# A change to a kernel

A Trainium2 kernel in raw Bass. Each change is traced through the code before it is run; then its result is given, and at the end why.

## The inputs

From the reference program:

~~~python
kernel_name = 'mk_xattn_seq_d1_seqx_r4_860e7f'
~~~

The reference program's inputs, by name, type and shape:

~~~text
x: float32 [8, 256, 320]
ctx_2048: float32 [8, 120, 512]
fside_Bx4x4_0: float32 [8, 4, 4]
L0_xattn_w_q: float32 [320, 320]
L0_xattn_w_k: float32 [512, 320]
L0_xattn_w_v: float32 [512, 320]
L0_xattn_w_k_ip: float32 [512, 320]
L0_xattn_w_v_ip: float32 [512, 320]
L0_xattn_w_out: float32 [320, 320]
L0_xattn_b_out: float32 [320]
~~~

## The kernel

This version passes the check below. Parts that the changes do not touch are left out, as marked.

~~~python
import itertools
from contextlib import ExitStack
import concourse.bass as bass
from concourse import mybir
F32 = mybir.dt.float32
F32R = mybir.dt.float32r
ALU = mybir.AluOpType
ACT = mybir.ActivationFunctionType
X = mybir.AxisListType.X
P = 128
B, S, D, C = 8, 256, 320, 512
H, DH = 20, 16
TEXT, IP = 112, 8
KEYS = TEXT + IP
BOX = IP // 2
GRID = 16
PAIRS = H // 2
QT = S // P
CC = C // P
XC = 3
DP = XC * P
GROUP = 4
GROUPS = H // GROUP
HPC = P // DH
SCALE = float(DH) ** -0.5
NEG = -10000.0 / SCALE
STACK = 3 * 32
SHIFT = 4
XG = 0
YG = XG + 1
SECOND = YG + QT
LOWER = SECOND + 1
SHIFT_ROWS = LOWER + 1
SMALL = SHIFT_ROWS + 2
IDENT = SMALL
SUM_COLS = IDENT + P
BLOCK = SUM_COLS + 3 * 32
CONSTS = BLOCK + DP
def constants():
# ... lines 40 to 55 left out
    for j in range(XC):
        d = np.arange(P)
        own = d // DH if j < 2 else d // 32
        c[:, BLOCK + j * P:BLOCK + (j + 1) * P] = head[:, None] == own[None, :]
    return c
def build(nc, xT, x, ctxT, ctx_ipT, bbox, wq, wk, wv, wk_ip, wv_ip, w_out, b_out, consts, out):
    ctx = ExitStack()
    with ctx:
        def sb(name, shape, dt=F32):
            return ctx.enter_context(nc.sbuf_tensor(name, shape, dt))
        def sem(name):
            return ctx.enter_context(nc.semaphore(name))
        k_dram = nc.dram_tensor("k_dram", (2, PAIRS, 2, DH, B, KEYS), F32, kind="Internal").ap()
        vip_dram = nc.dram_tensor("vip_dram", (IP, B, DP), F32, kind="Internal").ap()
        q_dram = nc.dram_tensor("q_dram", (2, 2, DP // 32, 32, S), F32, kind="Internal").ap()
        con = sb("con", [P, CONSTS])
        ident = con[:, IDENT:IDENT + P]
        raw = sb("raw", [P, PAIRS * 2 * S + B * D])
        w_raw = raw[:, 0:2 * CC * DP].rearrange("p (s j n) -> p s j n", s=2, j=CC)
# ... lines 75 to 95 left out
        half_keys = [slice(half * B // 2 * TEXT, (half + 1) * B // 2 * TEXT) for half in range(2)]
        box = sb("box", [P, B, BOX, 4])
        in_x = sb("in_x", [P, B, BOX])
        inside = sb("inside", [P, QT, B, BOX])
# ... lines 100 to 129 left out
        bank = [ctx.enter_context(nc.psum_tensor(f"bank{i}", [P, 512], F32)) for i in range(8)]
# ... lines 131 to 139 left out
        con_in, bias_in = sem("con_in"), sem("bias_in")
        x_in, xres_in, grid_in, box_in = (sem(n) for n in ("x_in", "xres_in", "grid_in", "box_in"))
        vr_in = [sem(f"vr_in{k}") for k in range(2)]
        ks_in, qs_in = ([sem(f"{n}{part}") for part in range(2)] for n in ("ks_in", "qs_in"))
        high, low, late_high = (sem(n) for n in ("high", "low", "late_high"))
        wv_low, vip_low, wo_low = (sem(n) for n in ("wv_low", "vip_low", "wo_low"))
        ctx_in = sem("ctx_in")
        zeroed, ones_set, mask_ready, mask_step = (sem(n) for n in ("zeroed", "ones_set", "mask_ready", "mask_step"))
        k_ready, kh_done, kl_done, k_stored = (sem(n) for n in ("k_ready", "kh_done", "kl_done", "k_stored"))
        vipn_ready, vipn_done, vipn_stored = (sem(n) for n in ("vipn_ready", "vipn_done", "vipn_stored"))
# ... lines 150 to 159 left out
        b_ready, p_done, z_ready, oz_ready = (sem(n) for n in ("b_ready", "p_done", "z_ready", "oz_ready"))
# ... lines 161 to 167 left out
        FIRST_SPLIT = len(splits)
        splits.append((kip_in, 32, cip_h[:], cip_l[:], cip_raw[:]))
        splits.append((kip_in, 32, wkip_h[:], wkip_l[:], w_raw[:, 1]))
        KIP_SPLIT = len(splits)
        splits.append((wq_in, 16, wq_h[:], wq_l[:], wq_raw[:]))
        Q_SPLIT = len(splits)
        splits.append((ctx_in, 16, *(t[:, :, half_keys[1]] for t in (ctx_h, ctx_l, ctx_raw))))
        K_SPLIT = len(splits)
        wo_raw, wvip_raw = w_raw[:, 0, 0:XC, 0:D], w_raw[:, 1]
        wvip_h, wvip_l = wkip_h, wkip_l
        EARLY = 6
        pair_parts = (slice(0, EARLY), slice(EARLY, PAIRS))
        whole = slice(0, PAIRS)
        def loads(c, part):
            return c + 1 if part == 0 or c == 0 else c
        late_splits = [(wv_in, wv_h[:], wv_l[:], wv_raw[:]), (vip_w_in, wvip_h[:], wvip_l[:], wvip_raw),
                       (wo_in, wo_h[:], wo_l[:], wo_raw)]
        def chunk_heads(c):
            if c < 2:
                return [(j, 4 * c + j, ab, ab) for ab in range(2) for j in range(4)]
            return [(j, 8 + j // 2, j % 2, 2) for j in range(4)]
        def exists(b):
            return not isinstance(b, int) or 0 <= b < B
        def b_banks(b):
            return b_bank if exists(b + 1) else b_bank + a_bank
        def sums_apart(b, c):
            return not exists(b + 1) and c > 0
        def sums(b, k, c):
            return a_bank[c - 1][:, 0:S] if sums_apart(b, c) else oz_bank[(k + c) % 2][:, S:2 * S]
        def ip_bank(b, k, part):
            return oz_bank[(k + part) % 2] if exists(b + 2) else spare[part]
        def every_step(engine, step):
            for b in range(B):
                step(b, b % 2)
        block = ctx.enter_context(nc.Block())
        @block.sync
        def _(sp):
            for j in range(CC):
                sp.dma_start(w_raw[:, 0, j, :], wk[:, j, :]).then_inc(wk_ctx_in[j], 16)
                sp.dma_start(ctx_raw[:, j, half_keys[0]], ctxT[:, j, half_keys[0]]).then_inc(wk_ctx_in[j], 16)
            sp.dma_start(con[:, 0:SMALL], consts[:, 0:SMALL]).then_inc(grid_in, 16)
            sp.dma_start(box[:].rearrange("p b m c -> p (b m c)"), bbox.partition_broadcast(P)).then_inc(box_in, 16)
            sp.dma_start(cip_raw[:], ctx_ipT).then_inc(kip_in, 16)
            sp.dma_start(w_raw[:, 1], wk_ip).then_inc(kip_in, 16)
            sp.dma_start(x_raw[:], xT[0]).then_inc(x_in, 16)
            sp.dma_start(wq_raw[:], wq).then_inc(wq_in, 16)
            sp.dma_start(ctx_raw[:, :, half_keys[1]], ctxT[:, :, half_keys[1]]).then_inc(ctx_in, 16)
            sp.dma_start(wv_raw[:], wv).then_inc(wv_in, 16)
            sp.dma_start(con[:, SMALL:], consts[:, SMALL:]).then_inc(con_in, 16)
            sp.wait_ge(high, KIP_SPLIT)
            sp.wait_ge(low, KIP_SPLIT)
            sp.dma_start(wvip_raw, wv_ip).then_inc(vip_w_in, 16)
            sp.dma_start(wo_raw, w_out).then_inc(wo_in, 16)
            sp.dma_start(bias[:], b_out.partition_broadcast(P)).then_inc(bias_in, 16)
            def keys(c, k, blk, part):
                pairs = whole if c == 1 else pair_parts[part]
                for ab in range(2):
                    r = 32 * blk + DH * ab
                    sp.dma_start(ks[k][r:r + DH, pairs, ab, :].bitcast(F32),
                                 k_dram[blk % 2, pairs, ab, :, c, :].rearrange("p d n -> d p n")).then_inc(ks_in[part], 16)
            def store_queries(c, k):
                if c >= 2:
                    for part in range(2):
                        sp.wait_ge(qs_in[part], 16 * 3 * loads(c - 2, part))
                for part, (done, tile) in enumerate(((qh_done, q_h), (ql_done, q_l))):
                    sp.wait_ge(done, 2 * (c + 1))
                    sp.dma_start(q_dram[k, part].rearrange("(m j) r n -> (j r) m n", m=XC),
                                 tile[:].bitcast(F32)).then_inc(q_stored, 16)
            def queries(c, k, part):
                sp.wait_ge(q_stored, 16 * 2 * (c + 1))
                pairs = whole if c == 1 else pair_parts[part]
                for blk, low_half in enumerate((0, 0, 1)):
                    sp.dma_start(qs[k][32 * blk:32 * blk + 32, pairs, :].bitcast(F32),
                                 q_dram[k, low_half, pairs].rearrange("a r n -> r a n")).then_inc(qs_in[part], 16)
            def shifts(c, k):
                for r, done, rows in ((STACK, sh_done, shift_h), (STACK + 2, sl_done, shift_l)):
                    sp.wait_ge(done, c + 1)
                    sp.dma_start(qs[k][r:r + 2, :, :].bitcast(F32), rows.bitcast(F32)).then_inc(shift_in, 16)
            def store(b):
                sp.wait_ge(y_done, QT * (b + 1))
                sp.dma_start(out[b].rearrange("(t p) d -> p t d", p=P), y[:]).then_inc(y_stored, 16)
            def residual(b):
                if not (isinstance(b, int) and b == 0):
                    sp.wait_ge(xb_done, b)
                sp.dma_start(x_res[:], x[b].rearrange("(t p) d -> p t d", p=P)).then_inc(xres_in, 16)
            def load_x(c):
                sp.wait_ge(xl_done, c)
                sp.wait_ge(xh_done, c)
                sp.dma_start(x_raw[:], xT[c]).then_inc(x_in, 16)
            def load_vr(c, k):
                if c > 1:
                    sp.wait_ge(vm_done, c - 1)
                sp.dma_start(vr[k][:], vip_dram[:, c].unsqueeze(0).to_broadcast([2 * HPC, IP, DP])).then_inc(vr_in[k], 16)
# ... lines 261 to 325 left out
        def _(pe):
            def three(out_ap, products, start=True, stop=True):
                for n, (lhsT, rhs) in enumerate(products):
                    mm = pe.matmul(out_ap, lhsT, rhs, start=start and n == 0, stop=stop and n == len(products) - 1)
                return mm
            def image_keys():
                pe.wait_ge(high, KIP_SPLIT)
                pe.wait_ge(low, KIP_SPLIT)
                for m in range(XC):
                    mm = three(ip_key_bank[:, 64 * m:64 * m + 64],
                               [(w[:, j, m * P:(m + 1) * P], t[:, j, 0:B * IP]) for j in range(CC)
                                for w, t in ((wkip_h, cip_h), (wkip_h, cip_l), (wkip_l, cip_h))])
                mm.then_inc(k_ready, 1)
            def project_k(half):
                for j in range(CC):
                    if half == 0:
                        pe.wait_ge(high, 2 * j + 2)
                        pe.wait_ge(low, 2 * j + 2)
                    for m in range(XC):
                        w_hi, w_lo = (w[:, j, m * P:(m + 1) * P] for w in (wk_h, wk_l))
                        n = half_keys[half]
                        mm = three(bank[2 * m + half][:, 0:448],
                                   [(w_hi, ctx_h[:, j, n]), (w_hi, ctx_l[:, j, n]), (w_lo, ctx_h[:, j, n])],
                                   start=j == 0, stop=j == CC - 1)
                        if j == CC - 1:
                            mm.then_inc(k_ready, 1)
            def image_values():
                pe.wait_ge(late_high, 2)
                pe.wait_ge(vip_low, 1)
                three(spare[1][:, 0:DP],
                      [(t[:, j, :], w[:, j, :]) for j in range(CC)
                       for t, w in ((cip_h, wvip_h), (cip_h, wvip_l), (cip_l, wvip_h))]).then_inc(vipn_ready, 1)
# ... lines 358 to 368 left out
            def project_v(b):
                if b >= 4:
                    pe.wait_ge(va_done, b - 3)
                n = slice(b * TEXT, (b + 1) * TEXT)
                three(v_bank[b % 4][0:TEXT, 0:D],
                      [(t[:, j, n], w[:, j, :]) for j in range(CC)
                       for t, w in ((ctx_h, wv_h), (ctx_h, wv_l), (ctx_l, wv_h))]).then_inc(va_ready, 1)
            def a_free(c, n):
                if n in (0, EARLY):
                    pe.wait_ge(qs_in[n // EARLY], 16 * 3 * loads(c, n // EARLY))
                    pe.wait_ge(ks_in[n // EARLY], 16 * 6 * loads(c, n // EARLY))
                if n >= 2 or not (isinstance(c, int) and c == 0):
                    pe.wait_ge(a_used, 2 * GROUPS * c + n - 1)
            def mul_a(k, n):
                t, g = n % QT, n // QT
                for p in range(2):
                    mm = pe.matmul(a_bank[n % 2][:, 2 * KEYS * p:2 * KEYS * (p + 1)],
                                   qs[k][0:STACK, 2 * g + p, t * P:(t + 1) * P],
                                   ks[k][0:STACK, 2 * g + p, :, :].rearrange("p a n -> p (a n)"),
                                   start=True, stop=True)
                mm.then_inc(a_ready, 1)
            def score_a(c, k, n):
                a_free(c, n)
                mul_a(k, n)
            def transpose_max(c):
                pe.wait_ge(a_used, 2 * GROUPS * c + 2 * GROUPS - 1)
                pe.wait_ge(a_max, 2 * GROUPS * (c + 1))
                for t in range(QT):
                    mm = pe.transpose(max_bank[0:H, t * P:(t + 1) * P], negmax[:, t].rearrange("p a n -> p (a n)"), ident)
                mm.then_inc(shift_ready, 1)
            def b_free(b, p):
                if p == 0:
                    pe.wait_ge(shift_in, 32 * (b + 1))
                    pe.wait_ge(ones_set, 4 if b else 2)
                banks = b_banks(b)
                if p >= len(banks):
                    pe.wait_ge(p_done, PAIRS * b + p + 1 - len(banks))
                elif p < 2 and not (isinstance(b, int) and b == 0):
                    pe.wait_ge(p_done, PAIRS * b + p - 1)
            def mul_b(b, k, p):
                banks = b_banks(b)
                for ab in range(2):
                    mm = pe.matmul(banks[p % len(banks)][0:TEXT, S * ab:S * ab + S],
                                   ks[k][0:STACK + SHIFT, p, ab, 0:TEXT],
                                   qs[k][0:STACK + SHIFT, p, :], start=True, stop=True)
                mm.then_inc(b_ready, 1)
            def score_b(b, k, p):
                b_free(b, p)
                mul_b(b, k, p)
            def transpose_ip(b, k, part):
                if part == 0:
                    pe.wait_ge(con_in, 16)
                    pe.wait_ge(ipp_done, b + 1)
                for c in (2,) if part == 0 else (0, 1):
                    for t in range(QT):
                        at = S * (c % 2) + t * P
                        mm = pe.transpose(ip_bank(b, k, part)[0:HPC * IP, at:at + P],
                                          ipp[:, t, HPC * c:HPC * (c + 1), :].rearrange("p h n -> p (h n)"), ident)
                mm.then_inc(ipt_ready, 1)
            def image_out(b, part):
                if part == 0:
                    pe.wait_ge(pih_done, 2 * (b + 1))
                    pe.wait_ge(pil_done, 2 * (b + 1))
                    pe.wait_ge(vip_done, b + 1)
                for c in (0, 1) if part == 0 else (2,):
                    cols = slice(c * P, (c + 1) * P)
                    mm = three(spare[1 - part][:, S * (c % 2):S * (c % 2) + S],
                               [(w[:, cols], pip[:, c, :]) for w in (vip_h, vip_l)])
                mm.then_inc(oip_ready, 1)
            def text_out(b, k, c):
                pe.wait_ge(p_done, PAIRS * b + (4, 8, 10)[c])
                if c == 0:
                    pe.wait_ge(v_done, b + 1)
                if c < 2 and exists(b + 2):
                    pe.wait_ge(pil_done, 2 * b + c + 1)
                if c == 2 or not (isinstance(b, int) and b == 0):
                    pe.wait_ge(ot_done, XC * b + c - 1)
                heads = chunk_heads(c)
                for n, (j, p, ab, _) in enumerate(heads):
                    mm = pe.matmul(oz_bank[(k + c) % 2][32 * j:32 * j + 32, 0:S], v[k][:, 2 * p + ab, :],
                                   probs[:, p, S * ab:S * ab + S],
                                   start=n < 4, stop=n >= len(heads) - 4, skip_group_check=True)
                if sums_apart(b, c):
                    mm.then_inc(oz_ready, 1)
            def text_sums(b, k, c):
                apart = sums_apart(b, c)
                if apart:
                    pe.wait_ge(p_done, PAIRS * b + (4, 8, 10)[c])
                heads = chunk_heads(c)
                for n, (j, p, ab, cols) in enumerate(heads):
                    mm = pe.matmul(sums(b, k, c)[32 * j:32 * j + 32, :],
                                   con[0:TEXT, SUM_COLS + 32 * cols:SUM_COLS + 32 * cols + 32],
                                   probs[:, p, S * ab:S * ab + S],
                                   start=apart and n < 4, stop=n >= len(heads) - 4, skip_group_check=True)
                mm.then_inc(z_ready if apart else oz_ready, 1)
            def project_out(b, t, chunks=range(XC)):
                q = slice(t * P, (t + 1) * P)
                for j in chunks:
                    if t == 0:
                        pe.wait_ge(onh_done, XC * b + j + 1)
                        pe.wait_ge(onl_done, XC * b + j + 1)
                    prods = (((on_h, wo_h), (on_h, wo_l), (on_l, wo_h)) if j < XC - 1 else
                             ((on_l, wo_h), (on_l, wo_l)))
                    mm = three(spare[t][:, 0:D], [(o[:, j, q], w[:, j, :]) for o, w in prods],
                               start=j == 0, stop=j == XC - 1)
                if j == XC - 1:
                    mm.then_inc(out_ready, 1)
            def step(b, k):
# ... lines 477 to 483 left out
                def more_a(n):
                    for _ in range(n):
                        score_a(c, 1 - k, a.pop(0))
                def both(p):
                    n = a.pop(0)
                    a_free(c, n)
                    b_free(b, p)
                    mul_a(1 - k, n)
                    mul_b(b, k, p)
                if not exists(b - 1):
# ... lines 494 to 499 left out
                    for p in range(4):
                        score_b(b, k, p)
                else:
                    score_b(b, k, 0)
                    if exists(b + 2):
                        pe.wait_ge(ot_done, XC * b)
                    else:
                        pe.wait_ge(y_done, QT * (b - 1))
                        pe.wait_ge(sl_done, c)
# ... lines 509 to 515 left out
                    elif exists(c):
                        score_b(b, k, 1)
                        more_a(2)
                        transpose_ip(b, k, 0)
                        transpose_ip(b, k, 1)
                        both(2)
                        both(3)
                    else:
                        for p in (1, 2, 3):
                            score_b(b, k, p)
                        transpose_ip(b, k, 0)
                        transpose_ip(b, k, 1)
                if not exists(c):
                    last_step(b, k)
                    return
                both(4)
                text_out(b, k, 0)
                both(5)
                text_sums(b, k, 0)
                both(6)
                if exists(b + 2):
                    pe.wait_ge(ql_done, 2 * (b + 3))
                image_out(b, 0)
                both(7)
                image_out(b, 1)
                both(8)
                both(9)
                if exists(b - 1):
                    pe.wait_ge(oi_done, 2 * b + 2)
                    project_out(b - 1, 0)
                transpose_max(c)
                if exists(b - 1):
                    project_out(b - 1, 1)
                for chunk in (1, 2):
                    text_out(b, k, chunk)
                    text_sums(b, k, chunk)
            def last_step(b, k):
                score_b(b, k, 4)
                score_b(b, k, 5)
                text_out(b, k, 0)
                score_b(b, k, 6)
                score_b(b, k, 7)
                text_sums(b, k, 0)
                score_b(b, k, 8)
                pe.wait_ge(pil_done, 2 * (b + 1))
                project_out(b - 1, 0)
                score_b(b, k, 9)
                project_out(b - 1, 1)
                text_sums(b, k, 1)
                pe.wait_ge(y_done, QT * b)
                image_out(b, 0)
                image_out(b, 1)
                text_out(b, k, 1)
                text_sums(b, k, 2)
                text_out(b, k, 2)
            project_k(0)
            image_keys()
            pe.wait_ge(high, Q_SPLIT)
            pe.wait_ge(low, Q_SPLIT)
            project_q(0)
            pe.wait_ge(high, K_SPLIT)
            pe.wait_ge(low, K_SPLIT)
            pe.wait_ge(kl_done, 4)
            project_k(1)
            pe.wait_ge(ql_done, 2)
            image_values()
            pe.wait_ge(late_high, 1)
            pe.wait_ge(wv_low, 1)
            pe.wait_ge(kl_done, 7)
            project_v(0)
            score_a(0, 0, 0)
            score_a(0, 0, 1)
            pe.wait_ge(vipn_done, 1)
            project_q(1)
            for n in range(2, 2 * GROUPS):
                score_a(0, 0, n)
                if n % 2 and n < 9:
                    project_v((n - 1) // 2)
            project_v(4)
            pe.wait_ge(ql_done, 4)
            transpose_max(0)
            for b in range(5, B):
                project_v(b)
            pe.wait_ge(va_done, B)
            pe.wait_ge(late_high, 3)
            pe.wait_ge(wo_low, 1)
            every_step(pe, step)
            pe.wait_ge(oi_done, 2 * B)
            for j in range(XC):
                for t in range(QT):
                    project_out(B - 1, t, [j])
        @block.scalar
        def _(act):
            copy = nc.scalar.copy
            nc.scalar.preload_act_table_set("natural_log_exp_and_others")
            def split(n):
                loaded, count, hi, _, raw = splits[n]
                act.wait_ge(loaded, count)
                copy(hi, raw).then_inc(high, 1)
            def split_x(c):
                act.wait_ge(x_in, 16 * (c + 1))
                copy(x_h[:, 0:2, :], x_raw[:, 0:2, :])
                nc.scalar.mul(x_h[:, 2, :], x_raw[:, 2, :], con[:, LOWER:LOWER + 1]).then_inc(xh_done, 1)
            def high_keys(m, half):
                n = XC * half + half + m + 1
                act.wait_ge(k_ready, n)
                copy(kc_h[m][:, 4 * half:4 * half + 4, 0:TEXT],
                     bank[2 * m + half][:, 0:448].rearrange("p (b n) -> p b n", b=4)).then_inc(kh_done, 1)
            def high_image_keys():
                act.wait_ge(k_ready, XC + 1)
                for m in range(XC):
                    ins = copy(kc_h[m][:, :, TEXT:KEYS],
                               ip_key_bank[:, 64 * m:64 * m + 64].rearrange("p (n b) -> p b n", b=B))
                ins.then_inc(kh_done, 1)
            def late_split(n):
                loaded, hi, _, raw = late_splits[n]
                act.wait_ge(loaded, 16)
                copy(hi, raw).then_inc(late_high, 1)
            for n in range(KIP_SPLIT):
                split(n)
            act.wait_ge(grid_in, 16)
            split_x(0)
            split(Q_SPLIT - 1)
            def high_q(c, part):
                act.wait_ge(q_ready, 2 * c + part + 1)
                if part == 0 and not (isinstance(c, int) and c == 0):
                    act.wait_ge(q_stored, 32 * c)
                if part == 0:
                    copy(q_h[:, 0:2, :], spare[0][:].rearrange("p (m n) -> p m n", m=2)).then_inc(qh_done, 1)
                else:
                    copy(q_h[:, 2, :], spare[1][:, 0:S]).then_inc(qh_done, 1)
            def values(c, k):
                if not (isinstance(c, int) and c < 2):
                    act.wait_ge(oz_ready, XC * (c - 1))
                src = v_all[:, c]
                copy(v[k][:, 0:16:2, 0:DH], src[:, 0:16:2, :])
                copy(v[k][:, 1:16:2, DH:32], src[:, 1:16:2, :])
                copy(v[k][:, 16:H, 0:DH], src[:, 16:H, :])
                copy(v[k][:, 16:H, DH:32], src[:, 16:H, :]).then_inc(v_done, 1)
            def high_shift(c):
                act.wait_ge(shift_ready, c + 1)
                if c:
                    act.wait_ge(shift_in, 32 * c)
                copy(shift_h, max_bank[0:H, 0:S]).then_inc(sh_done, 1)
            def image_exp(c):
                act.wait_ge(ipd_done, c + 1)
                if not (isinstance(c, int) and c == 0):
                    act.wait_ge(ipp_done, c)
                nc.scalar.activation(ipe[:], ipd[:], ACT.Exp, scale=SCALE).then_inc(ipe_done, 1)
            def probabilities(b, p):
                act.wait_ge(b_ready, PAIRS * b + p + 1)
                if p in (0, 4, 8) and not (isinstance(b, int) and b == 0):
                    act.wait_ge(oz_ready, XC * (b - 1) + p // 4 + 1)
                nc.scalar.activation(probs[:, p, :], b_banks(b)[p % len(b_banks(b))][0:TEXT, :], ACT.Exp,
                                     scale=SCALE).then_inc(p_done, 1)
            def high_ip(b, k, part):
                act.wait_ge(ipt_ready, 2 * b + part + 1)
                if part == 0:
                    if not (isinstance(b, int) and b == 0):
                        act.wait_ge(oip_ready, 2 * b)
                    copy(pip[0:64, 2, :], ip_bank(b, k, 0)[0:64, 0:S]).then_inc(pih_done, 1)
                else:
                    copy(pip[0:64, 0:2, :],
                         ip_bank(b, k, 1)[0:64, :].rearrange("p (m n) -> p m n", m=2)).then_inc(pih_done, 1)
            def image_part(b, part):
                act.wait_ge(oip_ready, 2 * b + part + 1)
                if part == 0:
                    if not (isinstance(b, int) and b == 0):
                        act.wait_ge(on_done, XC * b)
                    copy(oi[:, 0:2, :], spare[1][:].rearrange("p (m n) -> p m n", m=2)).then_inc(oi_done, 1)
                else:
                    copy(oi[:, 2, :], spare[0][:, 0:S]).then_inc(oi_done, 1)
            def high_out(b, c):
                act.wait_ge(on_done, XC * b + c + 1)
                if c == 0 and not (isinstance(b, int) and b == 0):
                    act.wait_ge(out_ready, QT * b)
                if c < 2:
                    copy(on_h[:, c, :], on[:, c, :]).then_inc(onh_done, 1)
                else:
                    nc.scalar.mul(on_h[:, c, :], on[:, c, :], con[:, SECOND:SECOND + 1]).then_inc(onh_done, 1)
            def seed(b, k, c):
                turn = (k + c) % 2
                if sums_apart(b, c):
                    act.wait_ge(z_ready, c)
                else:
                    act.wait_ge(oz_ready, XC * b + c + 1)
                if isinstance(b, int) and b == 0 and c == 0:
                    act.wait_ge(k_stored, 16 * 8)
                if c == 2 or not (isinstance(b, int) and b == 0):
                    act.wait_ge(ot_done, XC * b + c - 1)
                nc.scalar.activation(log_z[:, turn, :], sums(b, k, c), ACT.Ln).then_inc(log_done, 1)
                act.wait_ge(log_done, XC * b + c + 1)
                nc.scalar.activation(rz[:, turn, :], log_z[:, turn, :], ACT.Exp, scale=-1.0).then_inc(seed_done, 1)
            def step(b, k):
                c = b + 1
# ... lines 711 to 732 left out
                if exists(b + 3):
                    act.wait_ge(q_ready, 2 * (b + 3))
                    split_x(b + 3)
                probabilities(b, 4)
                values(c, 1 - k)
                probabilities(b, 5)
                seed(b, k, 0)
                probabilities(b, 6)
                image_part(b, 0)
                probabilities(b, 7)
                image_part(b, 1)
                probabilities(b, 8)
                probabilities(b, 9)
                high_shift(c)
                image_exp(c)
                seed(b, k, 1)
                high_out(b, 0)
                seed(b, k, 2)
            def last_step(b, k):
                probabilities(b, 2)
                probabilities(b, 3)
                high_out(b - 1, 1)
                high_ip(b, k, 0)
                high_ip(b, k, 1)
                high_out(b - 1, 2)
                probabilities(b, 4)
                probabilities(b, 5)
                probabilities(b, 6)
                seed(b, k, 0)
                probabilities(b, 7)
                probabilities(b, 8)
                probabilities(b, 9)
                seed(b, k, 1)
                image_part(b, 0)
                image_part(b, 1)
                seed(b, k, 2)
                for chunk in range(XC):
                    high_out(b, chunk)
            def copy_v(b):
                act.wait_ge(va_ready, b + 1)
                copy(v_all[:, b], v_bank[b % 4][0:TEXT, 0:D].rearrange("p (h d) -> p h d", h=H)).then_inc(va_done, 1)
            for m in range(XC):
                high_keys(m, 0)
            split(K_SPLIT - 1)
            high_image_keys()
            late_split(0)
            high_q(0, 0)
            high_q(0, 1)
            late_split(1)
            split_x(1)
            for m in range(XC):
                high_keys(m, 1)
            late_split(2)
            act.wait_ge(vipn_ready, 1)
            copy(vipn[:], spare[1][0:B * IP, 0:DP]).then_inc(vipn_done, 1)
            copy_v(0)
            high_q(1, 0)
            high_q(1, 1)
            act.wait_ge(q_ready, 4)
            split_x(2)
            for b in range(1, 5):
                copy_v(b)
            high_shift(0)
            image_exp(0)
# ... lines 797 to 803 left out
        def _(dve):
            sub = lambda o, a, b: nc.vector.tensor_tensor(o, a, b, ALU.subtract)
            def split(n):
                _, _, hi, lo, raw = splits[n]
                dve.wait_ge(high, n + 1)
                sub(lo, raw, hi).then_inc(low, 1)
            def low_keys(m, half):
                n = XC * half + half + m + 1
                b4 = slice(4 * half, 4 * half + 4)
                dve.wait_ge(kh_done, n)
                sub(kc_l[m][:, b4, 0:TEXT], bank[2 * m + half][:, 0:448].rearrange("p (b n) -> p b n", b=4),
                    kc_h[m][:, b4, 0:TEXT]).then_inc(kl_done, 1)
            def low_image_keys():
                dve.wait_ge(kh_done, XC + 1)
                for m in range(XC):
                    ins = sub(kc_l[m][:, :, TEXT:KEYS], ip_key_bank[:, 64 * m:64 * m + 64].rearrange("p (n b) -> p b n", b=B),
                              kc_h[m][:, :, TEXT:KEYS])
                ins.then_inc(kl_done, 1)
            dve_steps = itertools.count(1)
            def box_mask():
                def chained(ins):
                    ins.then_inc(mask_step, 1)
                    dve.wait_ge(mask_step, next(dve_steps))
                dve.wait_ge(grid_in, 16)
                dve.wait_ge(box_in, 16)
                xg = con[:, XG:XG + 1]
                chained(nc.vector.tensor_scalar(in_x[:], box[:, :, :, 0], xg, None, ALU.is_le))
                chained(nc.vector.scalar_tensor_tensor(in_x[:], box[:, :, :, 2], xg, in_x[:], ALU.is_ge, ALU.mult))
                for t in range(QT):
                    yg = con[:, YG + t:YG + t + 1]
                    o = inside[:, t]
                    chained(nc.vector.scalar_tensor_tensor(o, box[:, :, :, 1], yg, in_x[:], ALU.is_le, ALU.mult))
                    chained(nc.vector.scalar_tensor_tensor(o, box[:, :, :, 3], yg, o, ALU.is_ge, ALU.mult))
                chained(nc.vector.tensor_reduce(some[:], inside[:], X, ALU.max))
                nc.vector.tensor_scalar(mask[:, :, :, 0:BOX], some[:].unsqueeze(3).to_broadcast([P, QT, B, BOX]),
                                        NEG, None, ALU.mult)
                nc.vector.tensor_scalar(mask[:, :, :, BOX:IP], inside[:], -NEG, NEG, ALU.mult, ALU.add).then_inc(mask_ready, 1)
            for n in range(KIP_SPLIT):
                if n == FIRST_SPLIT:
                    box_mask()
                split(n)
            split(Q_SPLIT - 1)
            for m in range(XC):
                low_keys(m, 0)
            low_image_keys()
            split(K_SPLIT - 1)
            def low_q(c, part):
                dve.wait_ge(qh_done, 2 * c + part + 1)
                if part == 0:
                    sub(q_l[:, 0:2, :], spare[0][:].rearrange("p (m n) -> p m n", m=2), q_h[:, 0:2, :]).then_inc(ql_done, 1)
                else:
                    sub(q_l[:, 2, :], spare[1][:, 0:S], q_h[:, 2, :]).then_inc(ql_done, 1)
            low_q(0, 0)
            low_q(0, 1)
            dve.wait_ge(late_high, 1)
            sub(wv_l[:], wv_raw[:], wv_h[:]).then_inc(wv_low, 1)
            def read_a(c, n):
                t, g = n % QT, n // QT
                heads = slice(GROUP * g, GROUP * (g + 1))
                dve.wait_ge(a_ready, 2 * GROUPS * c + n + 1)
                if n == 0 and not (isinstance(c, int) and c == 0):
                    dve.wait_ge(shift_ready, c)
                    dve.wait_ge(ipd_done, c)
                s = a_bank[n % 2][:, 0:GROUP * KEYS].rearrange("p (h n) -> p h n", h=GROUP)
                nc.vector.tensor_reduce(negmax[:, t, :, 2 * g:2 * g + 2].rearrange("p a q -> p q a"),
                                        s[:, :, 0:TEXT].rearrange("p (q a) n -> p q a n", a=2), X, ALU.max,
                                        negate=True).then_inc(a_max, 1)
                nc.vector.tensor_tensor(ips[:, t, heads, :], s[:, :, TEXT:KEYS],
                                        mask[:, t, c, :].unsqueeze(1).to_broadcast([P, GROUP, IP]),
                                        ALU.add).then_inc(a_used, 1)
            def image_max(c):
                dve.wait_ge(a_used, 2 * GROUPS * (c + 1))
                nc.vector.tensor_reduce(ipm[:], ips[:], X, ALU.max).then_inc(ipm_done, 1)
            def low_shift(c):
                dve.wait_ge(sh_done, c + 1)
                if c:
                    dve.wait_ge(shift_in, 32 * c)
                sub(shift_l, max_bank[0:H, 0:S], shift_h).then_inc(sl_done, 1)
            def image_sum(c):
                dve.wait_ge(ipe_done, c + 1)
                nc.vector.tensor_reduce(ipz[:], ipe[:], X, ALU.add).then_inc(ipz_done, 1)
                dve.wait_ge(ipz_done, c + 1)
                if not (isinstance(c, int) and c == 0):
                    dve.wait_ge(ipp_done, c)
                nc.vector.reciprocal(ipr[:], ipz[:]).then_inc(ipr_done, 1)
            def low_ip(b, k, part):
                dve.wait_ge(pih_done, 2 * b + part + 1)
                if part == 0:
                    sub(pip[64:P, 2, :], ip_bank(b, k, 0)[0:64, 0:S], pip[0:64, 2, :]).then_inc(pil_done, 1)
                else:
                    sub(pip[64:P, 0:2, :], ip_bank(b, k, 1)[0:64, :].rearrange("p (m n) -> p m n", m=2),
                        pip[0:64, 0:2, :]).then_inc(pil_done, 1)
            def normalise(b, k, c):
                dve.wait_ge(seed_done, XC * b + c + 1)
                r, turn = XC * b + c, (k + c) % 2
                z = sums(b, k, c)
                nc.vector.tensor_tensor(z, z, rz[:, turn, :], ALU.mult).then_inc(zr_done, 1)
                dve.wait_ge(zr_done, r + 1)
                nc.vector.scalar_tensor_tensor(rz[:, turn, :], z, -2.0, rz[:, turn, :],
                                               ALU.add, ALU.mult).then_inc(rz_done, 1)
                dve.wait_ge(rz_done, r + 1)
                if c == 0 and not (isinstance(b, int) and b == 0):
                    dve.wait_ge(on_done, XC * b)
                dve.wait_ge(oz_ready, r + 1)
                nc.vector.scalar_tensor_tensor(ot[:, c, :], oz_bank[turn][:, 0:S], -1.0, rz[:, turn, :],
                                               ALU.mult, ALU.mult).then_inc(ot_done, 1)
            def add_image(b, c):
                dve.wait_ge(ot_done, XC * b + c + 1)
                dve.wait_ge(oi_done, 2 * b + 1 + c // 2)
                nc.vector.tensor_tensor(on[:, c, :], ot[:, c, :], oi[:, c, :], ALU.add).then_inc(on_done, 1)
            def low_out(b, c):
                dve.wait_ge(onh_done, XC * b + c + 1)
                sub(on_l[:, c, :], on[:, c, :], on_h[:, c, :]).then_inc(onl_done, 1)
            def last_chunk_out(b):
                dve.wait_ge(onh_done, XC * (b + 1))
                if not (isinstance(b, int) and b == 0):
                    dve.wait_ge(out_ready, QT * b)
                sub(on_l[:, 2, :], on[:, 2, :], on_h[:, 2, :]).then_inc(onl_done, 1)
            def add_residual(b, t):
                dve.wait_ge(out_ready, QT * b + t + 1)
                if t == 0:
                    dve.wait_ge(xb_done, b + 1)
                    if not (isinstance(b, int) and b == 0):
                        dve.wait_ge(y_stored, 16 * b)
                nc.vector.tensor_tensor(y[:, t, :], spare[t][:, 0:D], xb[:, t, :], ALU.add).then_inc(y_done, 1)
            def step(b, k):
                c = b + 1
                reads = [n for n in range(2 * GROUPS) if exists(c)]
                def some_a(n):
                    for _ in range(n):
                        if reads:
                            read_a(c, reads.pop(0))
                if not exists(c):
                    dve.wait_ge(on_done, XC * (b - 1) + 2)
                    add_image(b - 1, 2)
                some_a(2)
                low_ip(b, k, 0)
                some_a(1)
                low_ip(b, k, 1)
                some_a(1)
                if exists(b + 2):
                    low_q(b + 2, 0)
                    low_q(b + 2, 1)
                some_a(1)
                if not exists(c):
                    dve.wait_ge(onl_done, XC * (b - 1) + 2)
                    last_chunk_out(b - 1)
                some_a(5)
                if exists(c):
                    image_max(c)
                    low_shift(c)
                if exists(b - 1):
                    add_residual(b - 1, 0)
                    add_residual(b - 1, 1)
                normalise(b, k, 0)
                if exists(c):
                    image_sum(c)
                    normalise(b, k, 1)
                    normalise(b, k, 2)
                else:
                    normalise(b, k, 1)
                    add_image(b, 0)
                    add_image(b, 1)
                    low_out(b, 0)
                    low_out(b, 1)
                    normalise(b, k, 2)
                    add_image(b, 2)
            def ones(k):
                dve.wait_ge(zeroed, k + 4)
                for ab in range(2):
                    nc.vector.tensor_copy(
                        ks[k][STACK:STACK + SHIFT, :, ab, :],
                        con[STACK:STACK + SHIFT, SHIFT_ROWS + ab:SHIFT_ROWS + ab + 1].unsqueeze(2)
                        .to_broadcast([SHIFT, PAIRS, KEYS])).then_inc(ones_set, 1)
            for m in range(XC):
                low_keys(m, 1)
            dve.wait_ge(mask_ready, 1)
            for n in range(4):
                read_a(0, n)
            low_q(1, 0)
            low_q(1, 1)
            for n in range(4, 2 * GROUPS):
                read_a(0, n)
            image_max(0)
            low_shift(0)
            image_sum(0)
            ones(0)
            ones(1)
            every_step(dve, step)
            last_chunk_out(B - 1)
            add_residual(B - 1, 0)
            add_residual(B - 1, 1)
        @block.gpsimd
        def _(pool):
            sub = lambda o, a, b: nc.gpsimd.tensor_tensor(o, a, b, ALU.subtract)
            for tile in (v[0], v[1], ipp, ks[0]):
                nc.gpsimd.memset(tile[:].bitcast(F32) if tile is ks[0] else tile[:], 0.0).then_inc(zeroed, 1)
            def split_x(c):
                pool.wait_ge(xh_done, c + 1)
                sub(x_l[:], x_raw[:], x_h[:]).then_inc(xl_done, 1)
            def image_values(c):
                pool.wait_ge(vr_in[c % 2], 16 * (c // 2 + 1))
                if not (isinstance(c, int) and c == 0):
                    pool.wait_ge(vip_done, c)
                nc.gpsimd.tensor_tensor(vm[:], vr[c % 2][:], con[:, BLOCK:BLOCK + DP], ALU.mult).then_inc(vm_done, 1)
                if not (isinstance(c, int) and c == 0):
                    pool.wait_ge(oip_ready, 2 * c)
                pool.wait_ge(vm_done, c + 1)
                nc.gpsimd.tensor_tensor(vip_h[:], vm[:], con[:, BLOCK:BLOCK + DP], ALU.mult).then_inc(viph_done, 1)
                pool.wait_ge(viph_done, c + 1)
                sub(vip_l[:], vm[:], vip_h[:]).then_inc(vip_done, 1)
            def image_shift(c):
                pool.wait_ge(ipm_done, c + 1)
                if not (isinstance(c, int) and c == 0):
                    pool.wait_ge(ipe_done, c)
                nc.gpsimd.tensor_tensor(ipd[:], ips[:], ipm[:].unsqueeze(3).to_broadcast([P, QT, H, IP]),
                                        ALU.subtract).then_inc(ipd_done, 1)
            def image_norm(c):
                pool.wait_ge(ipr_done, c + 1)
                if not (isinstance(c, int) and c == 0):
                    pool.wait_ge(ipt_ready, 2 * c)
                nc.gpsimd.tensor_tensor(ipp[:, :, 0:H, :], ipe[:], ipr[:].unsqueeze(3).to_broadcast([P, QT, H, IP]),
                                        ALU.mult).then_inc(ipp_done, 1)
            def residual(b):
                pool.wait_ge(xres_in, 16 * (b + 1))
                if not (isinstance(b, int) and b == 0):
                    pool.wait_ge(y_done, QT * b)
                else:
                    pool.wait_ge(bias_in, 16)
                nc.gpsimd.tensor_tensor(xb[:], x_res[:], bias[:].unsqueeze(1).to_broadcast([P, QT, D]),
                                        ALU.add).then_inc(xb_done, 1)
            def output(b, c):
                pool.wait_ge(ot_done, XC * b + c + 1)
                pool.wait_ge(oi_done, 2 * b + 1 + c // 2)
                if c == 0 and not (isinstance(b, int) and b == 0):
                    pool.wait_ge(onl_done, XC * b)
                nc.gpsimd.tensor_tensor(on[:, c, :], ot[:, c, :], oi[:, c, :], ALU.add).then_inc(on_done, 1)
                if c < 2:
                    pool.wait_ge(onh_done, XC * b + c + 1)
                    sub(on_l[:, c, :], on[:, c, :], on_h[:, c, :]).then_inc(onl_done, 1)
            def last_chunk_out(b):
                pool.wait_ge(onh_done, XC * (b + 1))
                if not (isinstance(b, int) and b == 0):
                    pool.wait_ge(out_ready, QT * b)
                sub(on_l[:, 2, :], on[:, 2, :], on_h[:, 2, :]).then_inc(onl_done, 1)
            def step(b, k):
                if exists(b - 1) and exists(b + 1):
                    last_chunk_out(b - 1)
                if exists(b + 3):
                    split_x(b + 3)
                if exists(b + 1):
                    image_values(b + 1)
                    image_shift(b + 1)
                    output(b, 0)
                    image_norm(b + 1)
                    output(b, 1)
                    if exists(b + 2):
                        output(b, 2)
                residual(b)
            split_x(0)
            pool.wait_ge(late_high, 2)
            sub(wvip_l[:], wvip_raw, wvip_h[:]).then_inc(vip_low, 1)
            split_x(1)
            pool.wait_ge(k_ready, 7)
            nc.gpsimd.memset(ks[1][:].bitcast(F32), 0.0).then_inc(zeroed, 1)
            pool.wait_ge(late_high, 3)
            sub(wo_l[:], wo_raw, wo_h[:]).then_inc(wo_low, 1)
            image_shift(0)
            split_x(2)
            image_values(0)
            image_norm(0)
            every_step(pool, step)
def kernel(x, ctx_2048, fside_Bx4x4_0, L0_xattn_w_q, L0_xattn_w_k, L0_xattn_w_v, L0_xattn_w_k_ip,
           L0_xattn_w_v_ip, L0_xattn_w_out, L0_xattn_b_out):
    import numpy as np
    import concourse.bacc as bacc
    from concourse.bass_utils import run_bass_kernel_spmd
    x, ctx_all, box = (np.ascontiguousarray(a) for a in (x, ctx_2048, fside_Bx4x4_0))
    wq, wk, wv, wk_ip, wv_ip, w_out, b_out = (np.ascontiguousarray(a) for a in (
        L0_xattn_w_q, L0_xattn_w_k, L0_xattn_w_v, L0_xattn_w_k_ip, L0_xattn_w_v_ip, L0_xattn_w_out, L0_xattn_b_out))
    def by_chunk(rows):
        return np.ascontiguousarray(rows.reshape(-1, P, rows.shape[1]).transpose(1, 0, 2))
    def padded(w):
        return np.pad(w, ((0, 0), (0, DP - D)))
    rows = np.r_[0:D, 2 * P:D]
    out_rows = np.r_[0:2 * P, np.concatenate([np.r_[h * DH:(h + 1) * DH, h * DH:(h + 1) * DH] for h in range(16, H)])]
    xT = x.transpose(0, 2, 1)[:, rows, :].reshape(B, XC, P, S).transpose(0, 2, 1, 3)
    arrays = {
        "xT": xT,
        "x": x,
        "ctxT": by_chunk(ctx_all[:, :TEXT].reshape(B * TEXT, C).T),
        "ctx_ipT": by_chunk(np.tile(ctx_all[:, TEXT:].transpose(2, 1, 0).reshape(C, IP * B), (1, 2))),
        "bbox": box.reshape(B * BOX * 4),
        "wq": by_chunk(padded(wq)[rows]),
        "wk": by_chunk(padded(wk)),
        "wv": by_chunk(wv),
        "wk_ip": by_chunk(padded(wk_ip)),
        "wv_ip": by_chunk(wv_ip[:, out_rows]),
        "w_out": by_chunk(w_out[out_rows]),
        "b_out": b_out,
        "consts": constants(),
    }
    nc = bacc.Bacc("TRN2", target_bir_lowering=False, num_devices=1, dynamic_dma_scratch_size=1024)
    args = []
    for name, a in arrays.items():
        arrays[name] = a = np.ascontiguousarray(a)
        args.append(nc.dram_tensor(name, a.shape, mybir.dt.from_np(a.dtype), kind="ExternalInput").ap())
    args.append(nc.dram_tensor("out", (B, S, D), F32, kind="ExternalOutput").ap())
    build(nc, *args)
    r = run_bass_kernel_spmd(nc, [arrays], core_ids=[0])
    return r.results[0]["out"]
~~~

## The check

Each version is built for the chip and then run in the instruction-level simulator with its race detector on. The run must end, and the outputs must be finite and agree with the reference within bounds. A version can fail by a data race, a semaphore race, a deadlock, NaN or inf, wrong values, a read of memory that it has not written, or a refusal by the build. The simulator fills memory that was never written with NaN and refuses most reads of bytes that still belong to an earlier tile.

## Change 1, to the kernel above

~~~diff
--- before.py
+++ after.py
@@ -205,14 +205,14 @@
             for j in range(CC):
                 sp.dma_start(w_raw[:, 0, j, :], wk[:, j, :]).then_inc(wk_ctx_in[j], 16)
                 sp.dma_start(ctx_raw[:, j, half_keys[0]], ctxT[:, j, half_keys[0]]).then_inc(wk_ctx_in[j], 16)
-            sp.dma_start(con[:, 0:SMALL], consts[:, 0:SMALL]).then_inc(grid_in, 16)
-            sp.dma_start(box[:].rearrange("p b m c -> p (b m c)"), bbox.partition_broadcast(P)).then_inc(box_in, 16)
             sp.dma_start(cip_raw[:], ctx_ipT).then_inc(kip_in, 16)
             sp.dma_start(w_raw[:, 1], wk_ip).then_inc(kip_in, 16)
+            sp.dma_start(con[:, 0:SMALL], consts[:, 0:SMALL]).then_inc(grid_in, 16)
             sp.dma_start(x_raw[:], xT[0]).then_inc(x_in, 16)
             sp.dma_start(wq_raw[:], wq).then_inc(wq_in, 16)
             sp.dma_start(ctx_raw[:, :, half_keys[1]], ctxT[:, :, half_keys[1]]).then_inc(ctx_in, 16)
             sp.dma_start(wv_raw[:], wv).then_inc(wv_in, 16)
+            sp.dma_start(box[:].rearrange("p b m c -> p (b m c)"), bbox.partition_broadcast(P)).then_inc(box_in, 16)
             sp.dma_start(con[:, SMALL:], consts[:, SMALL:]).then_inc(con_in, 16)
             sp.wait_ge(high, KIP_SPLIT)
             sp.wait_ge(low, KIP_SPLIT)
@@ -541,6 +541,9 @@
                 both(8)
                 both(9)
                 if exists(b - 1):
+                    if b == 1:
+                        pe.wait_ge(late_high, 3)
+                        pe.wait_ge(wo_low, 1)
                     pe.wait_ge(oi_done, 2 * b + 2)
                     project_out(b - 1, 0)
                 transpose_max(c)
@@ -560,13 +563,13 @@
                 pe.wait_ge(pil_done, 2 * (b + 1))
                 project_out(b - 1, 0)
                 score_b(b, k, 9)
+                text_sums(b, k, 1)
                 project_out(b - 1, 1)
-                text_sums(b, k, 1)
+                text_sums(b, k, 2)
                 pe.wait_ge(y_done, QT * b)
                 image_out(b, 0)
                 image_out(b, 1)
                 text_out(b, k, 1)
-                text_sums(b, k, 2)
                 text_out(b, k, 2)
             project_k(0)
             image_keys()
@@ -597,8 +600,6 @@
             for b in range(5, B):
                 project_v(b)
             pe.wait_ge(va_done, B)
-            pe.wait_ge(late_high, 3)
-            pe.wait_ge(wo_low, 1)
             every_step(pe, step)
             pe.wait_ge(oi_done, 2 * B)
             for j in range(XC):
@@ -763,9 +764,9 @@
                 probabilities(b, 8)
                 probabilities(b, 9)
                 seed(b, k, 1)
+                seed(b, k, 2)
                 image_part(b, 0)
                 image_part(b, 1)
-                seed(b, k, 2)
                 for chunk in range(XC):
                     high_out(b, chunk)
             def copy_v(b):
@@ -839,8 +840,6 @@
                                         NEG, None, ALU.mult)
                 nc.vector.tensor_scalar(mask[:, :, :, BOX:IP], inside[:], -NEG, NEG, ALU.mult, ALU.add).then_inc(mask_ready, 1)
             for n in range(KIP_SPLIT):
-                if n == FIRST_SPLIT:
-                    box_mask()
                 split(n)
             split(Q_SPLIT - 1)
             for m in range(XC):
@@ -893,7 +892,7 @@
                 else:
                     sub(pip[64:P, 0:2, :], ip_bank(b, k, 1)[0:64, :].rearrange("p (m n) -> p m n", m=2),
                         pip[0:64, 0:2, :]).then_inc(pil_done, 1)
-            def normalise(b, k, c):
+            def refine(b, k, c):
                 dve.wait_ge(seed_done, XC * b + c + 1)
                 r, turn = XC * b + c, (k + c) % 2
                 z = sums(b, k, c)
@@ -901,6 +900,8 @@
                 dve.wait_ge(zr_done, r + 1)
                 nc.vector.scalar_tensor_tensor(rz[:, turn, :], z, -2.0, rz[:, turn, :],
                                                ALU.add, ALU.mult).then_inc(rz_done, 1)
+            def normalise(b, k, c):
+                r, turn = XC * b + c, (k + c) % 2
                 dve.wait_ge(rz_done, r + 1)
                 if c == 0 and not (isinstance(b, int) and b == 0):
                     dve.wait_ge(on_done, XC * b)
@@ -952,22 +953,30 @@
                 if exists(c):
                     image_max(c)
                     low_shift(c)
-                if exists(b - 1):
+                if exists(c):
+                    if exists(b - 1):
+                        add_residual(b - 1, 0)
+                        add_residual(b - 1, 1)
+                    refine(b, k, 0)
+                    normalise(b, k, 0)
+                    image_sum(c)
+                    for chunk in (1, 2):
+                        refine(b, k, chunk)
+                        normalise(b, k, chunk)
+                else:
+                    refine(b, k, 0)
+                    normalise(b, k, 0)
                     add_residual(b - 1, 0)
+                    refine(b, k, 1)
                     add_residual(b - 1, 1)
-                normalise(b, k, 0)
-                if exists(c):
-                    image_sum(c)
+                    refine(b, k, 2)
+                    add_image(b, 0)
                     normalise(b, k, 1)
-                    normalise(b, k, 2)
-                else:
-                    normalise(b, k, 1)
-                    add_image(b, 0)
+                    low_out(b, 0)
                     add_image(b, 1)
-                    low_out(b, 0)
-                    low_out(b, 1)
                     normalise(b, k, 2)
                     add_image(b, 2)
+                    low_out(b, 1)
             def ones(k):
                 dve.wait_ge(zeroed, k + 4)
                 for ab in range(2):
@@ -977,6 +986,7 @@
                         .to_broadcast([SHIFT, PAIRS, KEYS])).then_inc(ones_set, 1)
             for m in range(XC):
                 low_keys(m, 1)
+            box_mask()
             dve.wait_ge(mask_ready, 1)
             for n in range(4):
                 read_a(0, n)
@@ -1066,12 +1076,12 @@
             split_x(1)
             pool.wait_ge(k_ready, 7)
             nc.gpsimd.memset(ks[1][:].bitcast(F32), 0.0).then_inc(zeroed, 1)
+            image_shift(0)
+            split_x(2)
+            image_norm(0)
+            image_values(0)
             pool.wait_ge(late_high, 3)
             sub(wo_l[:], wo_raw, wo_h[:]).then_inc(wo_low, 1)
-            image_shift(0)
-            split_x(2)
-            image_values(0)
-            image_norm(0)
             every_step(pool, step)
 def kernel(x, ctx_2048, fside_Bx4x4_0, L0_xattn_w_q, L0_xattn_w_k, L0_xattn_w_v, L0_xattn_w_k_ip,
            L0_xattn_w_v_ip, L0_xattn_w_out, L0_xattn_b_out):
~~~

### Trace

1. The hunks, in order.
   - SP: the `con[:, 0:SMALL]` load (`grid_in`) goes behind the two `kip_in` loads, and the `box` load (`box_in`) behind `wv_raw`.
   - PE `step`: `late_high >= 3` and `wo_low >= 1` are now waited for only at `b == 1`, before `project_out(b - 1, 0)`. They are removed from before `every_step(pe, step)`.
   - PE `last_step`: `text_sums(b, k, 1)` goes before `project_out(b - 1, 1)`, and `text_sums(b, k, 2)` right after it (`a_bank`, `z_ready`).
   - ACT `last_step`: `seed(b, k, 2)` goes before the two `image_part` calls.
   - DVE: `box_mask()` goes behind `low_keys(m, 1)`. `normalise` is split into `refine` and `normalise`, and the last step is reordered.
   - Pool prologue: `image_shift(0)`, `split_x(2)`, `image_norm(0)`, `image_values(0)` now run before the `wo_l` subtract that increments `wo_low`.

2. SP order and `box_mask`. Does anything read `con[:, 0:SMALL]` or `box` before it lands? ACT has `act.wait_ge(grid_in, 16)` before `split_x(0)`. On DVE, `box_mask` opens with waits on `grid_in` and `box_in` at 16. `ones(0)`, which reads `SHIFT_ROWS`, comes later on DVE. `box`, `in_x` and `inside` are tensors of their own. `read_a(0, 0)` follows `dve.wait_ge(mask_ready, 1)`. All the moved loads stand before SP's first wait, so DVE cannot wait on a load that SP is holding back. Closed by those waits.

3. `refine`/`normalise` with `exists(c)`. The printed sequence is residuals, refine 0, normalise 0, `image_sum`, then refine and normalise for 1 and 2. That is the old instruction order. `normalise` keeps `dve.wait_ge(rz_done, r + 1)`. Nothing differs for b = 0..6.

4. Last step, b = 7, k = 1: banks. `b_banks(7)` is `b_bank + a_bank`. With two banks in each, p = 2, 6 use `a_bank[0]`, p = 3, 7 use `a_bank[1]`, and p = 8, 9 use `b_bank`. `text_sums(7, 1, 1)` writes `a_bank[0]` after `p_done >= 78`, so p = 0..7 have been read. `text_sums(7, 1, 2)` writes `a_bank[1]` after `p_done >= 80`. `z_ready` goes 1, 2, and `seed` waits for 1 and 2. No bank conflict here.

5. Last step: is there a cycle?
   - DVE `refine(0)` needs `seed_done` 22. `seed(0)` needs `oz_ready` 22 from `text_sums(0)`, which PE issues before `project_out(6, 0)`.
   - `add_residual(6, 0)` needs `out_ready` 13. `project_out(6, 0)` needs `onl_done` 21, which `last_chunk_out(6)` gives earlier on DVE.
   - `refine(1)` needs `seed(1)`, hence `z_ready` 1, hence p = 7. `add_residual(6, 1)` needs `project_out(6, 1)`, which follows `text_sums(1)` with no wait on DVE beyond that.
   - `seed(2)` needs `z_ready` 2 and `ot_done` 22. `normalise(0)` gives the latter before `refine(2)`, which also protects the shared `rz` and `log_z` turn.
   - `image_out` needs `y_done` 14, given by the two residuals. Then `oi_done` 15 frees `add_image(7, 0)`, `oz_ready` 23 frees `normalise(1)`, and `onh_done` 22 frees `low_out(7, 0)`.
   
   The chain ends with `onl_done` 22, 23, 24. There is no cycle.

6. `low_out(7, 0)` overwrites `on_l[:, 0]`, which `project_out(6, t)` reads. It waits for `onh_done` 22, and `high_out(7, 0)` had waited for `out_ready` 14. This pair is ordered.

7. The `wo` operands. The first printed `project_out` is in step 1 and now follows `late_high >= 3` and `wo_low >= 1`, so `wo_h` and `wo_l` are written before they are read. Pool's subtract needs only `late_high` 3 and what precedes it in Pool order. `image_values(0)` before it needs `vr_in`, which does not hang on `wo_low` in printed lines. No deadlock appears here. The operands are covered, but the removed wait also released the source of that subtract.

8. Who reuses `wo_raw`? `wo_raw` is `w_raw[:, 0, 0:XC, 0:D]`, and `w_raw` is `raw[:, 0:2 * CC * DP]`, columns 0..3071 of `raw`. `raw` has `PAIRS * 2 * S + B * D` = 5120 + 2560 columns. `probs`, indexed `[:, p, S * ab]`, has 10 × 512 = 5120 columns. `v_all`, indexed by batch, has 8 × 320 = 2560. The naming lines (75 to 129) are left out, but `raw` is sized exactly as `probs` followed by `v_all`. On that layout `wo_raw` occupies columns 0–319, 384–703 and 768–1087, on which `probs` p = 0, 1 and 2 fall in partitions 0..111. The reverse layout would put `copy_v(0)` on `wo_raw` before any printed `wo_low` wait, so `probs` first is the reading that fits the earlier version.

9. Is the write of `probs[:, 0, :]` in step 0 ordered behind Pool's read of `wo_raw`?
   - `probabilities(0, 0)` waits for `b_ready` 1 only.
   - `mul_b(0, 0, 0)` follows `shift_in >= 32` and `ones_set >= 2`. `ones` waits for `zeroed` 4 and 5, and the fifth increment is the `ks[1]` memset, before the `wo_l` subtract.
   - In the earlier version PE held `wo_low >= 1` before `every_step`, so every `b_ready` carried the ordering to ACT.
   - In the earlier version `ipd_done` came after the subtract in Pool's queue as well. Now `image_shift(0)`, `image_norm(0)` and `image_values(0)` all precede it, so `ipd_done`, `ipp_done` and `vip_done` say nothing about it.
   - The new wait sits after `both(9)` of step 1, when all ten pairs of batch 0 have been written.

   ACT's own read of `wo_raw` in `late_split(2)` is earlier on its queue than the `copy_v` copies, and PE's `va_done >= B`, which `b_ready` carries to ACT, covers it. The Trainium skill's overview has engines run in parallel and synchronise only by semaphores, so Pool's read and ACT's write are left unordered. Parts of PE `step` and ACT `step` are left out, but the diff adds no wait there.

10. Can it actually collide? Pool now waits for `vr_in[0]`, a DRAM round trip through `vip_dram`, and does three operations over `vm` before the subtract. PE meanwhile can score batch 0 once `shift_in` is there. The window is real, and a race detector working from ordering sees it regardless of timing. If the write lands first, `wo_l` is also wrong.

11. Weighing. The last step, the mask move and the load order hold. The one open fault is the early release of `wo_raw` in `raw`: ACT's `probs` writes in step 0 against Pool's `wo_l` subtract. It rests on an aliasing inferred from sizes, not on a printed line. The forecast is a data race in SBUF, met in step 0. If `probs` is not in `raw`, the version should pass.

Verdict before the run: it fails with a data race (chance of passing: 19 in 100).

### Result

The version failed with a data race.

~~~text
RaceCondition: Single-core race (core 0)
WRITE(raw) without proper synchronization with prior op READ(raw) which is Pool instruction #20, but this WRITE is only synchronized with Pool instructions through #16.
Prior Instruction I-3544 :  PL TensorTensor wait:S[late_high]>=3 out=[dt.float32r@wo_l_set:[[960, 128], [1, 960]]] in=[dt.float32@raw_set:[[7680, 128], [384, 3], [1, 320]], dt.float32r@wo_h_set:[[960, 128], [1, 960]]] op=AluOpType.subtract  update:S[wo_low]++1
Current Instruction I-2257 : ACT Activation wait:S[b_ready]>=1 out=[dt.float32@raw_set:[[7680, 112], [1, 512]]] in=[dt.float32@bank2_set:[[512, 112], [1, 512]], 0, 0.25, 0] func=ActivationFunctionType.Exp  update:S[p_done]++1
~~~

## Trying a fix

Step 9 found this. The READ is Pool's `wo_l` subtract, I-3544, Pool #20; the WRITE is I-2257, `probabilities(0, 0)`, ordered only through Pool #16. That exp, which waits only for `b_ready` 1, must also follow `wo_low` 1; waiting on ACT keeps PE's early release.

~~~diff
--- before.py
+++ after.py
@@ -666,4 +666,6 @@
             def probabilities(b, p):
                 act.wait_ge(b_ready, PAIRS * b + p + 1)
+                if b == 0 and p == 0:
+                    act.wait_ge(wo_low, 1)
                 if p in (0, 4, 8) and not (isinstance(b, int) and b == 0):
                     act.wait_ge(oz_ready, XC * (b - 1) + p // 4 + 1)
~~~

The wait orders the first `probs` write, and all later ones on ACT's queue, behind Pool's read. Pool's path to `wo_low` needs `vr_in[0]`, `ipe_done` 1 and `xh_done` 3; the printed ACT work for these precedes step 0. A cycle could only come through the left-out SP order before `load_vr(0, 0)`, which is unlikely. The rearranged last step, not reached before the race, is the other risk; its counts traced clean. Chance of passing: 85 in 100.

The patched version passed the check.

The run confirms that the ACT wait closes the race and that the rest of the change passes; the patched version was not run on a chip. The patch cures the fault: only the first exponential waits, and ACT's queue carries the order on. It gives up the overlap of batch 0's exponentials with Pool's `wo_l` subtract, and PE still stalls on `p_done` once its score banks are full. No other printed place needs the wait.

## Why change 1 failed

The rule that decides the case comes from the Trainium skill's overview: engines run in parallel and only semaphores order them. At least two orders protected these lines before the change: PE's `wo_low` wait before `every_step`, and the subtract standing ahead of `image_shift(0)`, whose `ipd_done` `image_exp(0)` waits for. On a chip the same order is open, so `wo_l` could be computed from overwritten weights (not run).

The trace in hindsight. Step 9 decided it, after step 8 had found the overlap. Step 8 rested on left-out lines: the sizes 5120 + 2560 = 7680 led to `probs` lying in `raw`. The message confirms that, with both accesses on `raw_set` and row 7680, though it prints no column offsets. The patched version keeps the late PE wait, the last-step reordering, the later `box_mask()` and the new Pool order, so the simulator's pass agrees with steps 2 to 7.

To carry over. When a wait is moved to the first reader of a result, check whether it also guarded reuse of the producer's source buffer; and when the producer moves later in its queue, check which semaphores incremented after it no longer vouch for that read.
